# A change to a kernel

A Trainium2 kernel in raw Bass. Each change is traced through the code before it is run; then its result is given, and at the end why.

## The inputs

From the reference program:

~~~python
kernel_name = 'mk_pixart_seq_d1_seqx_r2_67aa4b'
~~~

The reference program's inputs, by name, type and shape:

~~~text
x: float32 [16, 1024, 512]
ctx_1024: float32 [16, 64, 512]
cond_1024: float32 [16, 512]
L0_xcond_Wq: float32 [512, 512]
L0_xcond_bq: float32 [512]
L0_xcond_Wkv: float32 [512, 1024]
L0_xcond_bkv: float32 [1024]
L0_xcond_Wp: float32 [512, 512]
L0_xcond_bp: float32 [512]
L0_xcond_Wss_q: float32 [512, 1024]
L0_xcond_bss_q: float32 [1024]
L0_xcond_Wss_kv: float32 [512, 1024]
L0_xcond_bss_kv: float32 [1024]
~~~

## The kernel

This version passes the check below. Parts that the changes do not touch are left out, as marked.

~~~python
from contextlib import ExitStack
import concourse.bass as bass
from concourse import mybir
ALU = mybir.AluOpType
ACT = mybir.ActivationFunctionType
F32 = mybir.dt.float32
F32R = mybir.dt.float32r
# ... lines 8 to 13 stand in the diff
TOP = 2.0 ** 14
P_UNIT = 2.0 ** 6
def adaln_cross_attention(nc, x, ctx_in, cond, Wq, bq, Wkv, bkv, Wp, bp, Wss_q, bss_q, Wss_kv, bss_kv, out):
    B, LQ, H = x.shape
    LKV = ctx_in.shape[1]
    DH = 32
    NH = H // DH
    KC = H // P
    PER = LQ // P
    TILE = 4
    UNITS = B * PER
    PAIRS = NH // 2
    HPG = P // DH
# ... lines 27 to 31 left out
    with ExitStack() as ctx:
        def sb(name, shape, dt, stack=ctx):
            return stack.enter_context(nc.sbuf_tensor(name, shape, dt))
        def psum(name, shape):
            return ctx.enter_context(nc.psum_tensor(name, shape, F32))
        def sem(name):
            return ctx.enter_context(nc.semaphore(name))
        ps_s = psum("ps_s", [P, 2, 512])
        ps_t = psum("ps_t", [P, 2, 512])
        ps_q = psum("ps_q", [P, 512])
# ... lines 42 to 47 stand in the diff
        wk_lo_all = sb("wk_lo", [P, KC, H], F32R)
        wp_hi = sb("wp_hi", [P, KC, H], F16)
        wp_lo = sb("wp_lo", [P, KC, H], F16)
        w_tmp = sb("w_tmp", [P, KC, P], F32)
        w_hi = sb("w_hi", [P, KC, H], F16)
        w_lo = sb("w_lo", [P, KC, H], F16)
        with ExitStack() as scratch:
            cx = sb("cx", [P, CT, H], F32, scratch)[:, :, :]
        k16 = sb("k16", [P, B, 2, KC, LKV], F16)
        kb = sb("kb", [P, 2, KC, 2, LKV], F16)
        v_all = sb("v_all", [P, 2, B, PAIRS, DH], F16)
        vb = sb("vb", [P, 2, PAIRS, 2, DH], F16)
# ... lines 60 to 70 left out
        scale = sb("scale", [P, 4], F32)
# ... lines 72 to 74 left out
        y = sb("y", [P, 2, H], F32)
        cur_bq = sb("cur_bq", [P, KC], F32)
        cur_sc = sb("cur_sc", [P, KC], F32)
# ... lines 78 to 86 stand in the diff
        first_rows = sb("first_rows", [P, 2, H], F32)
        pt_hi = sb("pt_hi", [P, PAIRS, P], F16)
# ... lines 89 to 99 stand in the diff
        oT_hi = sb("oT_hi", [P, KC, P], F16)
        oT_lo = sb("oT_lo", [P, KC, P], F16)
        BSSQ, BSSKV, BQ, BK, BV = 0, 2 * KC, 4 * KC, 5 * KC, 6 * KC
        row_slots = first_rows[:, :, :]
        brow = o_slot[0:7 * KC, 0:P]
        c_row = row_slots[0:B, 0, :]
# ... lines 106 to 142 left out
        squares = wk_lo_all[:, :, :]
        wp_raw = xr[:, :, :]
        ld_small, ld_ctx, ld_wv, ld_wk, ld_wq, ld_wp, ld_bp = (
# ... lines 146 to 153 stand in the diff
        bq_mm, bq_ready = sem("bq_mm"), sem("bq_ready")
        c_stats, c_mv, c_pool, cx_ready, cx_turned, c_mul, c_mod, cT_hi_done, cT_done = (
            sem(n) for n in ("c_stats", "c_mv", "c_pool", "cx_ready", "cx_turned", "c_mul", "c_mod", "cT_hi_done",
                             "cT_done"))
        wv_hi_done, wv_done, wk_hi_done, wk_done = (
            sem(n) for n in ("wv_hi_done", "wv_done", "wk_hi_done", "wk_done"))
        k_mm, k_ready, v_mm, v_hi_done, v_lo_done, v_hi_placed, v_lo_placed = (
            sem(n) for n in ("k_mm", "k_ready", "v_mm", "v_hi_done", "v_lo_done", "v_hi_placed", "v_lo_placed"))
        squared, lim_done, lim_turned, lim_topped, lim_spread, lim_copied, lim_root, lim_step, k32_done, k_hi_done = (
            sem(n) for n in ("squared", "lim_done", "lim_turned", "lim_topped", "lim_spread", "lim_copied", "lim_root",
                             "lim_step", "k32_done", "k_hi_done"))
        wp_hi_done, wp_ready, bv_spread, bv_mm, bias_ready = (
            sem(n) for n in ("wp_hi_done", "wp_ready", "bv_spread", "bv_mm", "bias_ready"))
# ... lines 167 to 174 stand in the diff
            sem(n) for n in ("bq_staged", "q_mm", "q_hi_done", "q_done"))
        kb_done, vb_done = (sem(n) for n in ("kb_done", "vb_done"))
        s_mm, mx_done, sub_done, exp_done, p_turned, pt_hi_done, pt_done = (
            sem(n) for n in ("s_mm", "mx_done", "sub_done", "exp_done", "p_turned", "pt_hi_done", "pt_done"))
        half_done, den_done, rden_done, norm_done, pv_mm, oT_hi_done, oT_done = (
            sem(n) for n in ("half_done", "den_done", "rden_done", "norm_done", "pv_mm", "oT_hi_done", "oT_done"))
        out_mm, xr_ready, y_copied, y_ready = sem("out_mm"), sem("xr_ready"), sem("y_copied"), sem("y_ready")
        SCALED_SC, EXP_SCALED, Y_UNSCALED = 8, 11, 13
        x_units = x.rearrange("b (i p) d -> (b i) p d", p=P)
        out_units = out.rearrange("b (i p) d -> (b i) p d", p=P)
        def wait(eng, s, n):
            if not isinstance(n, int) or n > 0:
                eng.wait_ge(s, n)
        def unit(b, off):
            return PER * b + off
        def exists(b, off):
            return not isinstance(b, int) or 0 <= PER * b + off < UNITS
        def upto(b, off):
            n = PER * b + off + 1
            return min(max(n, 0), UNITS) if isinstance(b, int) else n
        def batch_exists(b):
            return not isinstance(b, int) or b < B
        def every_step(eng, step, prime=None):
            if prime:
# ... lines 199 to 213 stand in the diff
                    src = v16[part][LKV * hb:LKV * (hb + 1), t % 2, :]\
                        .rearrange("p (g e d) -> p g e d", e=2, d=DH)[:, :, par, :]
                    last = copy(v_all[LKV * par:LKV * (par + 1), part, 2 * t + hb, :, :], src)
# ... lines 217 to 219 left out
        def _(sp):
            sp.dma_start(c_row, cond).then_inc(ld_small, 16)
            for at, v, n in ((BSSQ, bss_q, 2 * KC), (BSSKV, bss_kv, 2 * KC), (BQ, bq, KC), (BK, bkv, 2 * KC)):
                sp.dma_start(brow[at:at + n, :], v.rearrange("(r c) -> r c", c=P)).then_inc(ld_small, 16)
            for k in range(KC):
                sp.dma_start(wss[0][:, k, :], Wss_kv[P * k:P * (k + 1), :]).then_inc(ld_ss[k], 16)
            sp.dma_start(cx, ctx_in.rearrange("b l d -> (b l) d").rearrange("(t p) d -> p t d", p=P)).then_inc(ld_ctx, 16)
            for k in range(KC):
                sp.dma_start(wss[1][:, k, :], Wss_q[P * k:P * (k + 1), :]).then_inc(ld_ssq[k], 16)
            sp.dma_start(wv_raw, Wkv[:, H:2 * H].rearrange("(k p) n -> p k n", p=P)).then_inc(ld_wv, 16)
            sp.dma_start(wq[:, :, :], Wq.rearrange("(k p) n -> p k n", p=P)).then_inc(ld_wq, 16)
            sp.dma_start(wk_raw, Wkv[:, 0:H].rearrange("(k p) n -> p k n", p=P)).then_inc(ld_wk, 16)
            sp.dma_start(bp_row[:, :], bp.rearrange("(a n) -> a n", a=1).partition_broadcast(P)).then_inc(ld_bp, 16)
            def load_x(b, off):
                if not exists(b, off):
                    return
                wait(sp, xh_ready, unit(b, off - 3))
                sp.dma_start(x_in[:, off % 4, :], x_units[unit(b, off)]).then_inc(x_loaded[off % 4], 16)
            def load_xr(b, off):
                if not exists(b, off):
# ... lines 240 to 248 stand in the diff
            for f in range(4, 12):
                load_x(0, f)
            sp.wait_ge(wp_ready, 2)
            sp.wait_ge(bv_mm, 1)
            for i in range(PER):
                step(0, i)
            with sp.Fori(1, B - 2) as b:
                for i in range(PER):
                    step(b, i)
# ... lines 258 to 263 stand in the diff
            pool.wait_ge(id_zero, 1)
# ... lines 265 to 281 stand in the diff
                pool.tensor_scalar(cveps[:, ts], cmv[:, ts, 1], EPS, 1.0, ALU.add, ALU.mult).then_inc(c_pool, 1)
                pool.wait_ge(c_pool, 2 * half + 1)
                pool.tensor_tensor(crstd[:, ts], cveps[:, ts], half_neg[:, ts], ALU.pow).then_inc(c_pool, 1)
            def context_lo(n):
                half, m = n // KC, n % KC
# ... lines 287 to 314 stand in the diff
                    pool.tensor_scalar(xh[:, s, :], x_in[:, off % 4, :], neg_mean[:, s:s + 1], rstd[:, s:s + 1],
                                       ALU.add, ALU.mult).then_inc(xh_ready, 1)
            def residual(b, off):
                if exists(b, off):
                    s = off % 4
                    wait(pool, bias_ready, 1)
                    wait(pool, xr_loaded[s], 16 * (2 * b + off // 4 + 1))
                    pool.tensor_tensor(xr[:, s, :], xr[:, s, :], bp_row[:, :], ALU.add).then_inc(xr_ready, 1)
# ... lines 323 to 336 left out
            def add_rows(b, off):
                if exists(b, off):
                    s = off % 4
                    wait(pool, y_copied, upto(b, off))
                    wait(pool, xr_ready, upto(b, off))
                    pool.tensor_tensor(xr[:, s, :], y[:, off % 2, :], xr[:, s, :], ALU.add).then_inc(y_ready, 1)
            def half_sums(b, off):
                if exists(b, off):
                    wait(pool, exp_done, upto(b, off))
                    wait(pool, den_done, unit(b, off))
                    pool.tensor_tensor(half_den[:, :, :], pr[:, off % 2, :, 0:LKV // 2], pr[:, off % 2, :, LKV // 2:LKV],
                                       ALU.add).then_inc(half_done, 1)
# ... lines 349 to 354 left out
            def key_lo(n):
                h, m = n // KC, n % KC
                pool.wait_ge(k_hi_done, n + 1)
                pool.tensor_tensor(k16[:, BH * h:BH * (h + 1), 1, m, :], k32[n % 2].rearrange("p (b l) -> p b l", b=BH),
                                   k16[:, BH * h:BH * (h + 1), 0, m, :], ALU.subtract).then_inc(k_ready, 1)
            def limits():
                pool.wait_ge(lim_copied, 1)
# ... lines 362 to 380 stand in the diff
                for n in range(2 * KC):
                    context_lo(n)
# ... lines 383 to 386 left out
                for t in range(CT):
                    if t > 0:
                        key_lo(t - 1)
                    if t < 6:
                        layernorm(t)
                    if 5 <= t < 7:
                        scaled_wq(0, t - 3)
# ... lines 394 to 399 stand in the diff
            act.wait_ge(c_copied, 1)
            act.activation(sig_t[:, :, :], c_t[:, :, :], ACT.Exp, scale=-1.0).then_inc(c_exp, 1)
            for side in range(2):
                act.wait_ge(mod_mm, side + 1)
                banks = (ps_s, ps_v)[side]
                act.copy(mod_rows[side].rearrange("b (a n) -> b a n", a=2), banks[0:B, :, :]).then_inc(mod_copied, 1)
# ... lines 406 to 412 stand in the diff
                    return
                s = (off // 4) % 2
                cols = slice(P * (off % 4), P * (off % 4 + 1))
                wait(act, xT_turned, upto(b, off))
                if off % 4 == 0:
                    wait(act, q_mm, unit(b, off - 4))
                act.copy(xT_hi[:, s, :, cols], x_bank(b, off).rearrange("p (k n) -> p k n", k=KC))\
                   .then_inc(xT_hi_done, 1)
            def turned_o(b, off):
                if not exists(b, off):
                    return
                wait(act, pv_mm, upto(b, off))
                wait(act, out_mm, unit(b, off))
                act.copy(oT_hi[:, :, :], ps_v[:, 0, :].rearrange("p (k n) -> p k n", k=KC)).then_inc(oT_hi_done, 1)
            def key_blocks(b):
# ... lines 428 to 436 stand in the diff
                        act.wait_ge(lim_step, Y_UNSCALED)
                    wait(act, out_mm, upto(b, off))
                    wait(act, y_ready, unit(b, off - 1))
                    act.activation(y[:, off % 2, :], ps_o[:, :], ACT.Copy, scale=y_unscale[:, 0:1]).then_inc(y_copied, 1)
            def values(b):
# ... lines 442 to 451 stand in the diff
                wait(act, q_done, PER * b)
                act.copy(cur_bq[:, :], bqT[:, b, :]).then_inc(bq_staged, 1)
                wait(act, bq_staged, b + 1)
            def turned_p(b, off, h):
                if not exists(b, off):
                    return
                wait(act, p_turned, 2 * unit(b, off) + h + 1)
                if h == 0:
                    wait(act, pv_mm, unit(b, off))
                act.copy(pt_hi[:, 4 * h:4 * h + 4, :], ps_t[:, h, :].rearrange("p (g n) -> p g n", g=4))\
                   .then_inc(pt_hi_done, 1)
            def query(b, off, bank=ps_q):
                if not exists(b, off):
                    return
                s, m = (off // 4) % 2, off % 4
                wait(act, q_mm, upto(b, off))
                if m == 0:
                    wait(act, s_mm, unit(b, off - 4))
                act.activation(q_hi[:, s, m, :], bank[:, :], ACT.Identity, bias=cur_bq[:, m:m + 1]).then_inc(q_hi_done, 1)
            def sum_rows(b, off):
# ... lines 472 to 484 stand in the diff
            def scaled_wq_hi(b, m):
                if not batch_exists(b):
                    return
                wait(act, w_tmp_done, KC * b + m + 1)
# ... lines 489 to 522 stand in the diff
                act.wait_ge(lim_step, SCALED_SC)
                ks = slice(KC // 2 * part, KC // 2 * (part + 1))
                act.activation(wp_hi[:, ks, :], wp_raw[:, ks, :], ACT.Copy, scale=scale[:, 3:4]).then_inc(wp_hi_done, 1)
            def prime():
                for n in range(2 * KC):
                    act.wait_ge(c_mod, n + 1)
                    act.copy(cT_hi[n // KC][:, n % KC, :], turned[n % TURNED]).then_inc(cT_hi_done, 1)
                    if KC < n < KC + 3:
                        scaled_wq_hi(0, n - KC - 1)
                    if n == 0:
                        act.wait_ge(ld_wq, 16)
                        act.wait_ge(squared, 1)
                        act.activation(squares, wq[:, :, :], ACT.Square, accum_out=lim[:, 0:1]).then_inc(squared, 1)
                    if n == KC - 1:
                        act.wait_ge(ld_wk, 16)
                        act.wait_ge(squared, 2)
                        act.activation(squares, wk_raw, ACT.Square, accum_out=lim[:, 1:2]).then_inc(squared, 1)
                        act.wait_ge(ld_wp, 16)
                        act.wait_ge(squared, 3)
                        act.activation(squares, wp_raw, ACT.Square, accum_out=lim[:, 3:4]).then_inc(squared, 1)
                        act.copy(wk_hi, wk_raw).then_inc(wk_hi_done, 1)
                act.wait_ge(wk_done, 1)
                def row_moments(f):
                    sum_rows(0, f)
                    sum_squares(0, f)
                for t in range(CT + 1):
                    if t < CT:
                        value_hi(t)
# ... lines 551 to 556 stand in the diff
                        turned_x(0, KC)
                    if t == CT:
                        query(0, 2, first_banks[0])
                        turned_x(0, KC + 2)
                        query(0, 3, first_banks[1])
                        turned_x(0, KC + 3)
# ... lines 563 to 566 left out
                    if t < 6:
                        row_moments(t)
                    if t == 7:
                        scaled_wq_hi(0, KC - 1)
                    if 2 <= t <= KC + 1:
                        turned_x(0, t - 2)
                    if t == KC + 1:
# ... lines 574 to 580 stand in the diff
                    if t == CT - 1:
                        turned_x(0, KC + 1)
            def key_hi(n):
                h, m = n // KC, n % KC
                act.wait_ge(k32_done, n + 1)
                act.copy(k16[:, BH * h:BH * (h + 1), 0, m, :], k32[n % 2].rearrange("p (b l) -> p b l", b=BH))\
                   .then_inc(k_hi_done, 1)
            def value_hi(t):
# ... lines 589 to 593 left out
                act.activation(v16[0][:, t % 2, :], ps_s[:, t % 2, :], ACT.Copy, scale=v_scale[:, 0:1])\
                   .then_inc(v_hi_done, 1)
            def value_hi_place(t):
# ... lines 597 to 606 stand in the diff
            dve.wait_ge(c_exp, 1)
            dve.tensor_scalar(sig_t[:, :, :], sig_t[:, :, :], 1.0, None, ALU.add).then_inc(silu_step, 1)
            dve.wait_ge(silu_step, 1)
            dve.reciprocal(sig_t[:, :, :], sig_t[:, :, :]).then_inc(silu_step, 1)
            dve.wait_ge(silu_step, 2)
            dve.wait_ge(c_copied, 2)
            dve.tensor_tensor(silu_t[:, :, :], sig_t[:, :, :], c_t[:, :, :], ALU.mult).then_inc(silu_step, 1)
# ... lines 614 to 621 left out
            def modulation(side):
# ... lines 623 to 626 left out
                for part, (o_ap, plus) in enumerate(zip(outs, (1.0, 0.0))):
                    bias = bias_t[:, at + KC * part:at + KC * (part + 1)].unsqueeze(2).to_broadcast([P, KC, B])
                    dve.scalar_tensor_tensor(out=o_ap, in0=ps[:, KC * part:KC * (part + 1), :], scalar=plus,
                                             in1=bias, op0=ALU.add, op1=ALU.add).then_inc(mod_ready, 1)
            modulation(0)
            dve.tensor_copy(bv_cols, bias_t[:, BV:BV + KC].unsqueeze(2).to_broadcast([P, KC, P])).then_inc(bv_spread, 1)
            for t in range(CT):
                if t % (CT // 2) == 0:
                    dve.wait_ge(c_pool, 4 * t // CT + 2)
                dve.tensor_scalar(cx[:, t, :], cx[:, t, :], cmv[:, t, 0:1], crstd[:, t:t + 1],
# ... lines 637 to 643 stand in the diff
                                (MAX_SC + 2, all_sc_kv), (MAX_SH, sh_q[:].rearrange("p k b -> p (k b)")),
                                (MAX_SH + 1, all_sh_kv), (MAX_SH + 2, all_sh_kv), (MAX_B, bias_t[:, BQ:BQ + KC]),
                                (MAX_B + 1, bias_t[:, BK:BK + KC])):
                    dve.tensor_reduce(lim[:, at:at + 1], src, AX_X, ALU.max, apply_absolute_value=True)\
                       .then_inc(lim_done, 1)
            def limits_top():
                dve.wait_ge(lim_turned, 1)
                dve.tensor_reduce(lim_top[0:LIMS, :], ps_o[0:LIMS, 0:P], AX_X, ALU.max).then_inc(lim_topped, 1)
# ... lines 652 to 657 left out
            def scales():
# ... lines 659 to 662 left out
                dve.tensor_tensor(lim_sum[:, :], lim_sum[:, :], lim_f[:, :], ALU.mult).then_inc(lim_step, 1)
                dve.wait_ge(lim_step, 2)
                dve.scalar_tensor_tensor(out=lim_sum[:, :], in0=lim_sum[:, :], scalar=float((H * P) ** 0.5),
                                         in1=lim_all[:, MAX_B:LIMS], op0=ALU.mult, op1=ALU.add).then_inc(lim_step, 1)
# ... lines 667 to 670 left out
                dve.reciprocal(lim_sum[:, :], lim_sum[:, :]).then_inc(lim_step, 1)
# ... lines 672 to 675 left out
                dve.tensor_scalar(v_scale[:, :], scale[:, 2:3], 1.0 / P_UNIT, None, ALU.mult).then_inc(lim_step, 1)
                dve.tensor_scalar(one_sc[:, :, :], one_sc[:, :, :], scale[:, 0:1], None, ALU.mult)\
                   .then_inc(lim_step, 1)
                dve.tensor_tensor(exp_scale[:, :], scale[:, 0:1], scale[:, 1:2], ALU.mult).then_inc(lim_step, 1)
                dve.wait_ge(lim_step, 9)
                dve.reciprocal(exp_scale[:, :], exp_scale[:, :]).then_inc(lim_step, 1)
                dve.wait_ge(lim_step, 10)
                dve.tensor_scalar(exp_scale[:, :], exp_scale[:, :], DH ** -0.5, None, ALU.mult).then_inc(lim_step, 1)
                dve.tensor_tensor(y_unscale[:, :], scale[:, 2:3], scale[:, 3:4], ALU.mult).then_inc(lim_step, 1)
                dve.wait_ge(lim_step, 12)
                dve.reciprocal(y_unscale[:, :], y_unscale[:, :]).then_inc(lim_step, 1)
            def keys(n):
# ... lines 688 to 690 left out
                dve.tensor_scalar(k32[n % 2], ps_v[:, n % 2, :], bias_t[:, BK + m:BK + m + 1], scale[:, 1:2],
                                  ALU.add, ALU.mult).then_inc(k32_done, 1)
            def value_lo(t):
# ... lines 694 to 696 left out
                dve.scalar_tensor_tensor(out=v16[1][:, s, :], in0=ps_s[:, s, :], scalar=v_scale[:, 0:1],
                                         in1=v16[0][:, s, :], op0=ALU.mult, op1=ALU.subtract).then_inc(v_lo_done, 1)
# ... lines 699 to 701 left out
            def turned_x(b, off):
                if not exists(b, off):
                    return
                s = (off // 4) % 2
                cols = slice(P * (off % 4), P * (off % 4 + 1))
                wait(dve, xT_hi_done, upto(b, off))
                dve.tensor_tensor(xT_lo[:, s, :, cols], x_bank(b, off).rearrange("p (k n) -> p k n", k=KC),
                                  xT_hi[:, s, :, cols], ALU.subtract).then_inc(xT_done, 1)
            def turned_o(b, off):
                if not exists(b, off):
                    return
                wait(dve, oT_hi_done, upto(b, off))
                dve.tensor_tensor(oT_lo[:, :, :], ps_v[:, 0, :].rearrange("p (k n) -> p k n", k=KC),
                                  oT_hi[:], ALU.subtract).then_inc(oT_done, 1)
            def weight_sums(b, off):
                if exists(b, off):
                    wait(dve, half_done, upto(b, off))
                    wait(dve, rden_done, unit(b, off))
                    dve.tensor_reduce(den[:, :], half_den[:, :, :], AX_X, ALU.add).then_inc(den_done, 1)
            def denominators(b, off):
# ... lines 722 to 728 stand in the diff
                wait(dve, rden_done, upto(b, off))
                for h in range(2):
                    hs = slice(HALF * h, HALF * (h + 1))
                    dve.scalar_tensor_tensor(out=pr[:, off % 2, hs, :], in0=pr[:, off % 2, hs, :], scalar=P_UNIT,
                                             in1=rden[:, hs].unsqueeze(2).to_broadcast([P, HALF, LKV]),
                                             op0=ALU.mult, op1=ALU.mult).then_inc(norm_done, 1)
            def score_max(b, off, h):
                if exists(b, off):
                    wait(dve, s_mm, upto(b, off))
                    wait(dve, sub_done, 2 * unit(b, off))
# ... lines 739 to 741 left out
            def softmax_shift(b, off):
                if not exists(b, off):
                    return
                wait(dve, p_turned, 2 * unit(b, off - 1))
                for h in range(2):
                    hs = slice(HALF * h, HALF * (h + 1))
                    wait(dve, mx_done, 2 * unit(b, off) + h + 1)
# ... lines 749 to 751 left out
            def turned_p(b, off, h):
                if not exists(b, off):
                    return
                wait(dve, pt_hi_done, 2 * unit(b, off) + h + 1)
                dve.tensor_tensor(pt_lo[:, 4 * h:4 * h + 4, :], ps_t[:, h, :].rearrange("p (g n) -> p g n", g=4),
                                  pt_hi[:, 4 * h:4 * h + 4, :], ALU.subtract).then_inc(pt_done, 1)
            def query(b, off, bank=ps_q):
                if not exists(b, off):
                    return
                s, m = (off // 4) % 2, off % 4
                wait(dve, q_hi_done, upto(b, off))
                if m == 0:
                    wait(dve, s_mm, unit(b, off - 4))
# ... lines 765 to 778 stand in the diff
                    wp_low(i)
                normalise_p(b, i - 1)
                query(b, i + 4)
            def wp_low(part):
                dve.wait_ge(wp_hi_done, part + 1)
                ks = slice(KC // 2 * part, KC // 2 * (part + 1))
                dve.scalar_tensor_tensor(out=wp_lo[:, ks, :], in0=wp_raw[:, ks, :], scalar=scale[:, 3:4],
                                         in1=wp_hi[:, ks, :], op0=ALU.mult, op1=ALU.subtract)\
                   .then_inc(wp_ready, 1)
            def output_bias():
                dve.wait_ge(bv_mm, 1)
                dve.wait_ge(ld_bp, 16)
                dve.tensor_tensor(bp_row[:, :], ps_o[:, :], bp_row[:, :], ALU.add).then_inc(bias_ready, 1)
            def prime():
# ... lines 793 to 797 left out
                for n in range(2 * KC):
# ... lines 799 to 810 left out
                    dve.tensor_tensor(seg, seg, sh, ALU.add).then_inc(c_mod, 1)
# ... lines 812 to 830 left out
                dve.tensor_scalar(bqT[:, :, :], bqT[:, :, :], scale[:, 0:1], None, ALU.mult).then_inc(bq_ready, 1)
# ... lines 832 to 860 left out
        def _(pe):
# ... lines 862 to 930 left out
            def turn_x(b, off):
                if not exists(b, off):
                    return
                wait(pe, xh_ready, upto(b, off))
# ... lines 935 to 940 stand in the diff
            def project(b, off, bank=ps_q, spare=0):
                if not exists(b, off):
                    return
                s, m = (off // 4) % 2, off % 4
                if m == 0:
                    wait(pe, xT_done, upto(b, off + 3))
                if off % PER < 4:
                    wait(pe, w_done, KC * (b + off // PER) + m + 1)
                wait(pe, q_done, unit(b, off) - spare)
# ... lines 950 to 957 left out
            def score(b, off):
                if not exists(b, off):
                    return
                s = (off // 4) % 2
                cols = slice(P * (off % 4), P * (off % 4 + 1))
# ... lines 963 to 969 stand in the diff
                        for e in range(2):
                            rows = slice(64 * e, 64 * (e + 1))
                            last = pe.matmul(ps_s[:, e, P * m:P * (m + 1)], q[rows, s, m, cols],
                                             kb[rows, part, m, :, :].rearrange("p h l -> p (h l)"),
                                             start=(n == 0), stop=(n == 2))
                last.then_inc(s_mm, 1)
            def turn_p(b, off):
                if not exists(b, off):
                    return
                for h in range(2):
                    wait(pe, norm_done, 2 * unit(b, off) + h + 1)
                    if h == 0 and isinstance(b, int) and b == 0:
                        wait(pe, xT_done, PER)
                    wait(pe, pt_done, 2 * unit(b, off - 1) + h + 1)
                    for g in range(4):
                        pair = 4 * h + g
                        last = pe.transpose(ps_t[:, h, P * g:P * (g + 1)],
                                            pr[:, off % 2, 2 * pair:2 * pair + 2, :].rearrange("p h l -> p (h l)"),
                                            ident[:, :])
                    last.then_inc(p_turned, 1)
            def weigh(b, off):
                if not exists(b, off):
                    return
# ... lines 993 to 1000 stand in the diff
                        for e in range(2):
                            last = pe.matmul(ps_v[64 * e:64 * (e + 1), 0, P * m:P * (m + 1)],
                                             vb[:, part, 2 * m + e, :, :].rearrange("p h c -> p (h c)"),
                                             pt[:, 4 * e + m, :], start=(n == 0), stop=(n == 2))
                last.then_inc(pv_mm, 1)
            def project_out(b, off):
# ... lines 1007 to 1010 left out
                wait(pe, oT_done, upto(b, off))
                wait(pe, y_copied, unit(b, off))
# ... lines 1013 to 1015 left out
                        last = pe.matmul(ps_o[:, :], ot[:, k, :], w[:, k, :], start=(n == 0), stop=(n == 3 * KC - 1))
                        n += 1
# ... lines 1018 to 1028 stand in the diff
                value_rows(0)
                pe.wait_ge(squared, 4)
                pe.wait_ge(lim_done, 8)
                pe.transpose(ps_o[0:LIMS, 0:P], lim[:, :], ident[:, :]).then_inc(lim_turned, 1)
# ... lines 1033 to 1080 left out
~~~

## The check

Each version is built for the chip and then run in the instruction-level simulator with its race detector on. The run must end, and the outputs must be finite and agree with the reference within bounds. A version can fail by a data race, a semaphore race, a deadlock, NaN or inf, wrong values, a read of memory that it has not written, or a refusal by the build. The simulator fills memory that was never written with NaN and refuses most reads of bytes that still belong to an earlier tile.

## Change 1, to the kernel above

~~~diff
--- before.py
+++ after.py
@@ -8,6 +8,7 @@
 F16 = mybir.dt.float16
 U32 = mybir.dt.uint32
 AX_X = mybir.AxisListType.X
+AX_XY = mybir.AxisListType.XY
 P = 128
 EPS = 1e-5
 EXPONENT_BITS = 0x7F800000
@@ -42,6 +43,7 @@
         ps_o = psum("ps_o", [P, 512])
         ps_v = psum("ps_v", [P, 2, 512])
         first_banks = (ps_q, ps_o)
+        rden = ps_v[:, 1, 0:NH]
         ident = sb("ident", [P, P], F32)
         wq = sb("wq", [P, KC, H], F32)
         wk_hi_all = sb("wk_hi", [P, KC, H], F32R)
@@ -78,9 +80,8 @@
         half_neg = sb("half_neg", [P, CT], F32)
         x_in = sb("x_in", [P, 4, H], F32)
         xr = sb("xr", [P, 4, H], F32)
-        over_h = sb("over_h", [P, 2], F32)
-        var = sb("var", [P, 2], F32)
-        eps = sb("eps", [P, 1], F32)
+        k_mask = sb("k_mask", [P, 2], F32)
+        v_mask = sb("v_mask", [P, 2], F32)
         veps = sb("veps", [P, 2], F32)
         rstd = sb("rstd", [P, 2], F32)
         xh = sb("xh", [P, 2, H], F32)
@@ -89,11 +90,9 @@
         pt_lo = sb("pt_lo", [P, PAIRS, P], F16)
         mx = sb("mx", [P, NH], F32)
         den = sb("den", [P, NH], F32)
-        rden = sb("rden", [P, NH], F32)
         v_scale = sb("v_scale", [P, 1], F32)
         half_den = sb("half_den", [P, NH, LKV // 2], F32)
         junk = sb("junk", [P, H], F16)
-        row_sum = sb("row_sum", [P, 2], F32)
         row_sq = sb("row_sq", [P, 2], F32)
         neg_mean = sb("neg_mean", [P, 2], F32)
         o_slot = sb("o_slot", [P, H], F32)[:, :]
@@ -146,8 +145,8 @@
             sem(n) for n in ("ld_small", "ld_ctx", "ld_wv", "ld_wk", "ld_wq", "ld_wp", "ld_bp"))
         ld_ss = [sem(f"ld_ss{k}") for k in range(KC)]
         ld_ssq = [sem(f"ld_ssq{k}") for k in range(KC)]
-        id_zero, id_ready, consts_ready, bd_ready = (
-            sem(n) for n in ("id_zero", "id_ready", "consts_ready", "bd_ready"))
+        id_zero, id_ready, consts_ready, masks_ready = (
+            sem(n) for n in ("id_zero", "id_ready", "consts_ready", "masks_ready"))
         small_turned, c_copied, c_exp, silu_step, mod_mm, mod_copied, mod_turned, mod_ready = (
             sem(n) for n in ("small_turned", "c_copied", "c_exp", "silu_step", "mod_mm", "mod_copied", "mod_turned",
                              "mod_ready"))
@@ -167,8 +166,8 @@
         x_loaded = [sem(f"x_loaded{i}") for i in range(4)]
         xr_loaded = [sem(f"xr_loaded{i}") for i in range(4)]
         stored = [sem(f"stored{i}") for i in range(4)]
-        row_stats, mean_ready, ln_step, xh_ready, xT_turned, xT_hi_done, xT_done = (
-            sem(n) for n in ("row_stats", "mean_ready", "ln_step", "xh_ready", "xT_turned", "xT_hi_done", "xT_done"))
+        row_stats, ln_step, xh_ready, xT_turned, xT_hi_done, xT_done = (
+            sem(n) for n in ("row_stats", "ln_step", "xh_ready", "xT_turned", "xT_hi_done", "xT_done"))
         sc_staged, w_tmp_done, w_hi_done, w_done = (
             sem(n) for n in ("sc_staged", "w_tmp_done", "w_hi_done", "w_done"))
         bq_staged, q_mm, q_hi_done, q_done = (
@@ -199,15 +198,16 @@
                 prime()
             for i in range(PER):
                 step(0, i)
-            with eng.Fori(1, B - 1) as b:
+            with eng.Fori(1, B - 2) as b:
                 for i in range(PER):
                     step(b, i)
-            for i in range(PER):
-                step(B - 1, i)
+            for b in (B - 2, B - 1):
+                for i in range(PER):
+                    step(b, i)
             for i in range(4):
                 step(B, i)
         def x_bank(b, off):
-            return ps_t[:, 0, :] if isinstance(b, int) and unit(b, off) < PER else ps_v[:, 1, :]
+            return ps_t[:, 0, :] if isinstance(b, int) and unit(b, off) < PER else ps_v[:, 0, :]
         def place(copy, part, t):
             for hb in range(2):
                 for par in range(2):
@@ -240,9 +240,15 @@
                     return
                 wait(sp, stored[off % 4], 16 * (2 * b + off // 4))
                 sp.dma_start(xr[:, off % 4, :], x_units[unit(b, off)]).then_inc(xr_loaded[off % 4], 16)
+            def store(b, off):
+                if not exists(b, off):
+                    return
+                wait(sp, y_ready, upto(b, off))
+                sp.dma_start(out_units[unit(b, off)], xr[:, off % 4, :]).then_inc(stored[off % 4], 16)
             def step(b, i):
+                store(b, i - 4)
                 load_x(b, i + 12)
-                load_xr(b, i)
+                load_xr(b, i - 1)
             for f in range(4):
                 load_x(0, f)
             sp.dma_start(wp_raw, Wp.rearrange("(k p) n -> p k n", p=P)).then_inc(ld_wp, 16)
@@ -258,6 +264,10 @@
             for b in (B - 2, B - 1):
                 for i in range(PER):
                     step(b, i)
+            for i in range(4):
+                step(B, i)
+            for s in stored:
+                sp.wait_ge(s, 16 * (UNITS // 4))
         @block.gpsimd
         def _(pool):
             pool.memset(ident[:, :], 0.0).then_inc(id_zero, 1)
@@ -265,17 +275,12 @@
             pool.affine_select(out=ident[:, :], in_=ident[:, :], compare_op=ALU.not_equal, fill=1.0,
                                base=0, pattern=[[-1, P]], channel_multiplier=1).then_inc(id_ready, 1)
             pool.memset(half_neg[:, :], -0.5).then_inc(consts_ready, 1)
-            pool.memset(eps[:, :], EPS).then_inc(consts_ready, 1)
-            pool.memset(over_h[:, 0:1], -1.0 / H).then_inc(consts_ready, 1)
-            pool.memset(over_h[:, 1:2], 1.0 / H).then_inc(consts_ready, 1)
             pool.memset(one_half[:, :], 0.5).then_inc(consts_ready, 1)
             pool.memset(ones[:, :], 1.0).then_inc(consts_ready, 1)
             pool.memset(lim[:, 0:MAX_SC + 3], 0.0).then_inc(consts_ready, 1)
             pool.memset(lim[:, MAX_SC + 3:MAX_SC + 4], H ** -0.5).then_inc(consts_ready, 1)
             pool.memset(lim[:, MAX_SC + 4:LIMS], 0.0).then_inc(consts_ready, 1)
-            pool.memset(kb[:, :, :, :, :], 0.0).then_inc(bd_ready, 1)
-            pool.memset(vb[:, :, :, :, :], 0.0).then_inc(bd_ready, 1)
-            pool.wait_ge(consts_ready, 9)
+            pool.wait_ge(consts_ready, 6)
             for half in range(2):
                 ts = slice(CT // 2 * half, CT // 2 * (half + 1))
                 pool.wait_ge(c_mv, CT // 2 * (half + 1))
@@ -287,28 +292,22 @@
                 pool.wait_ge(cT_hi_done, n + 1)
                 pool.tensor_tensor(cT_lo[half][:, m, :], turned[n % TURNED], cT_hi[half][:, m, :].bitcast(F32),
                                    ALU.subtract).then_inc(cT_done, 1)
-            def mean(b, off):
-                if exists(b, off):
-                    s = off % 2
-                    wait(pool, xh_ready, unit(b, off - 1))
-                    wait(pool, row_stats, 2 * unit(b, off) + 1)
-                    pool.tensor_tensor(neg_mean[:, s:s + 1], row_sum[:, s:s + 1], over_h[:, 0:1], ALU.mult)\
-                        .then_inc(mean_ready, 1)
+            def await_rows(b, off):
+                if exists(b, off):
+                    wait(pool, row_stats, 2 * upto(b, off))
             def moments(b, off):
                 if not exists(b, off):
                     return
                 s = off % 2
-                wait(pool, row_stats, 2 * upto(b, off))
-                pool.tensor_tensor(var[:, s:s + 1], row_sq[:, s:s + 1], over_h[:, 1:2], ALU.mult).then_inc(ln_step, 1)
-                wait(pool, ln_step, 3 * unit(b, off) + 1)
-                pool.tensor_tensor(veps[:, s:s + 1], var[:, s:s + 1], eps[:, :], ALU.add).then_inc(ln_step, 1)
-                wait(pool, ln_step, 3 * unit(b, off) + 2)
+                pool.tensor_scalar(veps[:, s:s + 1], row_sq[:, s:s + 1], 1.0 / H, EPS, ALU.mult, ALU.add)\
+                    .then_inc(ln_step, 1)
+                wait(pool, ln_step, 2 * unit(b, off) + 1)
                 pool.tensor_tensor(rstd[:, s:s + 1], veps[:, s:s + 1], half_neg[:, 0:1], ALU.pow)\
                     .then_inc(ln_step, 1)
             def await_moments(b, off):
                 if exists(b, off):
                     wait(pool, xT_turned, unit(b, off - 1))
-                    wait(pool, ln_step, 3 * upto(b, off))
+                    wait(pool, ln_step, 2 * upto(b, off))
             def normalise(b, off):
                 if exists(b, off):
                     s = off % 2
@@ -362,19 +361,19 @@
                 pool.tensor_tensor(lim_f[:, :], lim_all[:, 0:MAX_SC], one_half[:, :], ALU.pow).then_inc(lim_root, 1)
             def step(b, i):
                 half_sums(b, i - 1)
-                mean(b, i + 8)
-                add_rows(b, i - 4)
-                moments(b, i + 8)
-                await_moments(b, i + 8)
-                residual(b, i - 3)
-                normalise(b, i + 8)
                 if 2 <= i <= 5:
                     scaled_wq_lo(b + 1, i - 2)
                 if 1 <= i <= 4:
                     scaled_wq(b + 1, i - 1)
+                await_rows(b, i + 9)
+                residual(b, i - 2)
+                moments(b, i + 9)
+                await_moments(b, i + 9)
+                add_rows(b, i - 4)
+                normalise(b, i + 9)
             def prime():
                 def layernorm(f):
-                    mean(0, f)
+                    await_rows(0, f)
                     moments(0, f)
                     await_moments(0, f)
                     normalise(0, f)
@@ -394,6 +393,7 @@
                 layernorm(6)
                 layernorm(7)
                 key_lo(CT - 1)
+                layernorm(8)
             every_step(pool, step, prime)
         @block.scalar
         def _(act):
@@ -406,7 +406,7 @@
             act.wait_ge(ld_wv, 16)
             act.wait_ge(mod_turned, 1)
             act.copy(wv_hi, wv_raw).then_inc(wv_hi_done, 1)
-            act.wait_ge(consts_ready, 9)
+            act.wait_ge(consts_ready, 6)
             act.activation(squares, wv_raw, ACT.Square, accum_out=lim[:, 2:3]).then_inc(squared, 1)
             def turned_x(b, off):
                 if not exists(b, off):
@@ -428,9 +428,9 @@
                 if not batch_exists(b):
                     return
                 wait(act, s_mm, PER * b)
-                for r in range(HPG):
-                    rows = slice(DH * r, DH * (r + 1))
-                    act.copy(kb[rows, :, :, r % 2, :], k16[rows, b, :, :, :]).then_inc(kb_done, 1)
+                for r in range(2):
+                    act.activation(kb[:, :, :, r, :], k16[:, b, :, :, :], ACT.Copy, scale=k_mask[:, r:r + 1])\
+                       .then_inc(kb_done, 1)
             def output(b, off):
                 if exists(b, off):
                     if isinstance(b, int) and b == 0:
@@ -442,10 +442,9 @@
                 if not batch_exists(b):
                     return
                 wait(act, pv_mm, PER * b)
-                for part in range(2):
-                    for par in range(2):
-                        rows = slice(LKV * par, LKV * (par + 1))
-                        act.copy(vb[rows, part, :, par, :], v_all[rows, part, b, :, :]).then_inc(vb_done, 1)
+                for par in range(2):
+                    act.activation(vb[:, :, :, par, :], v_all[:, :, b, :, :], ACT.Copy, scale=v_mask[:, par:par + 1])\
+                       .then_inc(vb_done, 1)
             def query_bias(b):
                 if not batch_exists(b):
                     return
@@ -472,13 +471,11 @@
                 if exists(b, off):
                     wait(act, x_loaded[off % 4], 16 * (2 * b + off // 4 + 1))
                     wait(act, row_stats, 2 * unit(b, off))
-                    wait(act, mean_ready, unit(b, off - 1))
-                    act.activation(junk[:, :], x_in[:, off % 4, :], ACT.Copy,
-                                   accum_out=row_sum[:, off % 2:off % 2 + 1]).then_inc(row_stats, 1)
+                    wait(act, xh_ready, unit(b, off - 1))
+                    act.activation(junk[:, :], x_in[:, off % 4, :], ACT.Copy, scale=-1.0 / H,
+                                   accum_out=neg_mean[:, off % 2:off % 2 + 1]).then_inc(row_stats, 1)
             def sum_squares(b, off):
                 if exists(b, off):
-                    wait(act, mean_ready, upto(b, off))
-                    wait(act, ln_step, 3 * unit(b, off - 1))
                     wait(act, row_stats, 2 * unit(b, off) + 1)
                     act.activation(junk[:, :], x_in[:, off % 4, :], ACT.Square, bias=neg_mean[:, off % 2:off % 2 + 1],
                                    accum_out=row_sq[:, off % 2:off % 2 + 1]).then_inc(row_stats, 1)
@@ -489,34 +486,29 @@
                 wait(act, q_mm, PER * (b - 1) + 4 + m + 1)
                 act.copy(w_hi[:, :, m * P:(m + 1) * P], w_tmp[:, :, :]).then_inc(w_hi_done, 1)
             def step(b, i):
-                sum_rows(b, i + 8)
                 output(b, i - 4)
-                if not (isinstance(b, int) and b == 0 and i == 0):
-                    turned_x(b, i + 7)
                 turned_o(b, i - 3)
                 turned_p(b, i - 2, 0)
                 turned_p(b, i - 2, 1)
-                sum_squares(b, i + 8)
-                if isinstance(b, int) and b == 0 and i in (0, 1):
-                    wp_high(i)
-                if 2 <= i <= 5:
-                    scaled_wq_hi(b + 1, i - 2)
-                if i == 4:
-                    query_bias(b + 1)
-                if i == 2:
-                    values(b)
-                query(b, i + 4)
-                if i == 7:
-                    key_blocks(b + 1)
+                sum_rows(b, i + 9)
                 if exists(b, i):
                     if isinstance(b, int) and b == 0 and i == 0:
                         act.wait_ge(lim_step, EXP_SCALED)
                     wait(act, sub_done, 2 * upto(b, i))
                     act.activation(pr[:, i % 2], pr[:, i % 2], ACT.Exp, scale=exp_scale[:, 0:1]).then_inc(exp_done, 1)
-                if exists(b, i - 4):
-                    s = (i - 4) % 4
-                    wait(act, y_ready, upto(b, i - 4))
-                    act.dma_start(out_units[unit(b, i - 4)], xr[:, s, :]).then_inc(stored[s], 16)
+                turned_x(b, i + 8)
+                if i == 4:
+                    query_bias(b + 1)
+                query(b, i + 4)
+                sum_squares(b, i + 9)
+                if isinstance(b, int) and b == 0 and i in (0, 1):
+                    wp_high(i)
+                if 2 <= i <= 5:
+                    scaled_wq_hi(b + 1, i - 2)
+                if i == 1:
+                    values(b)
+                if i == 7:
+                    key_blocks(b + 1)
             def wp_high(part):
                 act.wait_ge(k_mm, 2 * KC)
                 act.wait_ge(ld_wp, 16)
@@ -551,6 +543,7 @@
                     if t == CT:
                         row_moments(6)
                         row_moments(7)
+                        row_moments(8)
                     if t == 6:
                         scaled_wq_hi(0, KC - 2)
                     if t == CT - 1:
@@ -574,7 +567,7 @@
                         act.wait_ge(bq_ready, 2)
                         query_bias(0)
                         act.wait_ge(k_ready, KC)
-                        act.wait_ge(bd_ready, 2)
+                        act.wait_ge(masks_ready, 2)
                         key_blocks(0)
                     if CT - 2 <= t < CT:
                         query(0, t - CT + 2, first_banks[t % 2])
@@ -597,10 +590,13 @@
                 act.wait_ge(v_hi_done, t + 1)
                 place(act.copy, 0, t).then_inc(v_hi_placed, 1)
             every_step(act, step, prime)
-            for s in stored:
-                act.wait_ge(s, 16 * (UNITS // 4))
         @block.vector
         def _(dve):
+            dve.wait_ge(id_ready, 1)
+            dve.tensor_reduce(k_mask[:, :], ident[:].rearrange("p (a j n) -> p j a n", j=2, n=DH), AX_XY, ALU.add)\
+               .then_inc(masks_ready, 1)
+            dve.tensor_reduce(v_mask[:, :], ident[:].rearrange("p (j n) -> p j n", j=2), AX_X, ALU.add)\
+               .then_inc(masks_ready, 1)
             dve.wait_ge(small_turned, 2)
             dve.tensor_copy(c_t[:, :, :], ps_t[:, 1, 0:KC * B].rearrange("p (k b) -> p k b", k=KC)).then_inc(c_copied, 1)
             dve.tensor_copy(bias_t[:, :], ps_t[:, 0, 0:7 * KC]).then_inc(c_copied, 1)
@@ -637,7 +633,7 @@
                                   ALU.subtract, ALU.mult).then_inc(cx_ready, 1)
             def limits():
                 dve.wait_ge(mod_ready, 4)
-                dve.wait_ge(consts_ready, 9)
+                dve.wait_ge(consts_ready, 6)
                 all_sc_kv = sc_kv[:].rearrange("p k b -> p (k b)")
                 all_sh_kv = sh_kv[:].rearrange("p k b -> p (k b)")
                 for at, src in ((MAX_SC, one_sc[:].rearrange("p b k -> p (b k)")), (MAX_SC + 1, all_sc_kv),
@@ -722,7 +718,7 @@
                 if exists(b, off):
                     wait(dve, den_done, upto(b, off))
                     wait(dve, norm_done, 2 * unit(b, off))
-                    dve.reciprocal(rden[:, :], den[:, :]).then_inc(rden_done, 1)
+                    dve.reciprocal(rden, den[:, :]).then_inc(rden_done, 1)
             def normalise_p(b, off):
                 if not exists(b, off):
                     return
@@ -765,14 +761,13 @@
                 dve.scalar_tensor_tensor(out=q_lo[:, s, m, :], in0=bank[:, :], scalar=cur_bq[:, m:m + 1],
                                          in1=q_hi[:, s, m, :], op0=ALU.add, op1=ALU.subtract).then_inc(q_done, 1)
             def step(b, i):
-                if not (isinstance(b, int) and b == 0 and i == 0):
-                    turned_x(b, i + 7)
                 turned_o(b, i - 3)
                 score_max(b, i, 0)
                 score_max(b, i, 1)
                 softmax_shift(b, i)
                 turned_p(b, i - 2, 0)
                 turned_p(b, i - 2, 1)
+                turned_x(b, i + 8)
                 weight_sums(b, i - 1)
                 denominators(b, i - 1)
                 if isinstance(b, int) and b == 0 and i in (0, 1):
@@ -935,6 +930,7 @@
                 wait(pe, xT_done, unit(b, off))
                 if isinstance(b, int) and unit(b, off) >= PER:
                     wait(pe, k32_done, CT)
+                wait(pe, oT_done, upto(b, off - 11))
                 for k in range(KC):
                     last = pe.transpose(x_bank(b, off)[:, P * k:P * (k + 1)], xh[:, off % 2, P * k:P * (k + 1)], ident[:, :])
                 last.then_inc(xT_turned, 1)
@@ -963,7 +959,7 @@
                 if off % 4 == 0:
                     wait(pe, q_done, upto(b, off + 3))
                 if off % PER == 0:
-                    wait(pe, kb_done, HPG * (b + 1))
+                    wait(pe, kb_done, 2 * (b + 1))
                 wait(pe, sub_done, 2 * unit(b, off))
                 for m in range(KC):
                     for n, (q, part) in enumerate(((q_hi, 0), (q_lo, 0), (q_hi, 1))):
@@ -993,8 +989,9 @@
                 if isinstance(b, int) and b == 0:
                     wait(pe, k32_done, CT)
                 if off % PER == 0:
-                    wait(pe, vb_done, 4 * (b + off // PER + 1))
+                    wait(pe, vb_done, 2 * (b + off // PER + 1))
                 wait(pe, oT_done, unit(b, off))
+                wait(pe, xT_done, upto(b, off + 10))
                 wait(pe, pt_done, 2 * upto(b, off))
                 for m in range(KC):
                     for n, (pt, part) in enumerate(((pt_hi, 0), (pt_hi, 1), (pt_lo, 0))):
@@ -1018,11 +1015,11 @@
                 last.then_inc(out_mm, 1)
             def step(b, i):
                 score(b, i)
+                turn_p(b, i - 2)
                 project(b, i + 4)
+                turn_x(b, i + 8)
                 project_out(b, i - 3)
-                turn_x(b, i + 8)
                 weigh(b, i - 2)
-                turn_p(b, i - 1)
             def prime():
                 pe.wait_ge(cT_done, KC)
                 pe.wait_ge(wv_done, 1)
~~~

### Trace

1. Hunks in order.
- `AX_XY` is added. `rden` becomes `ps_v[:, 1, 0:NH]`.
- `over_h`, `var`, `eps`, `row_sum` and SBUF `rden` go. `k_mask` and `v_mask` [P,2] come.
- `bd_ready` becomes `masks_ready`, and `mean_ready` goes.
- `every_step` runs `Fori(1, B - 2)` and unrolls B-2 and B-1. `x_bank` moves from `ps_v` bank 1 to bank 0.
- SP takes over the stores, and `load_xr` moves to i-1. `consts_ready` goes from 9 to 6, and the memsets of `kb`, `vb` go.
- Pool: `mean` is dropped, two-op `moments`, reordered step, offset i+9, `layernorm(8)` in prime.
- ACT: masked `key_blocks` and `values`, `neg_mean` direct from the accumulator, reordered step, `values` at i==1, `row_moments(8)`.
- DVE: mask reduces, `turned_x(b, i + 8)`. PE: new waits on `oT_done` and `xT_done`, counts for `kb_done` and `vb_done`, `turn_p(b, i - 2)`.

2. Loop bounds. The `i==7` calls and `i + 8` groups fit PER=8. Offset i+9 at b=B-3, i=7 gives unit 8B-8, which exists. At b=B-2 it gives 8B, which does not, and that batch is now unrolled, so `exists` drops it. SP `i + 12` at b=B-3 gives 8B-5. Bounds hold.

3. Constants. Remaining increments are `half_neg`, `one_half`, `ones` and three `lim` memsets: 6. All three printed waits say 6.

4. Masks. `ident` viewed as (a j n), n=32, reduced over a and n, gives 1 where (p//32)%2==j. The old rows of block r went to `r % 2`, the same. `v_mask` is 1 where p//64==j, matching `LKV * par` for LKV=64. DVE first waits `id_ready`; ACT waits `masks_ready` 2 before `key_blocks(0)`. The pair r=0,1 now writes every byte of `kb`, and par=0,1 every byte of `vb`, so are the removed memsets missed? No: the masked product writes zeros there. `k16` is full-partition from `key_hi` and `key_lo`, so no NaN is multiplied. `Copy` with a [P,1] scale is already used for `wp_hi`. Two increments per batch match `2 * (b + 1)`.

5. `v_all` at the earlier `values(0)`, step 1. ACT's own places are followed by waits on its later `row_stats`. By then ACT has also waited `sub_done` from DVE step 1 and `xh_ready` 9 from the last layernorm in pool prime. Whichever of those engines placed the low part in its prime is ordered. The exact placing lines are left out.

6. `rden` in PSUM. DVE writes fp32 there, which the Trainium skill's PSUM page allows, and `normalise_p` has only one PSUM tensor input (`pr` is SBUF). Bank 1's last printed PE users are the keys; DVE drained them itself in prime before `denominators(0, 0)` at step 1. x has left that bank, and `weigh` uses bank 0. Reads wait `rden_done`; rewriting waits `norm_done`. No engine meets DVE on the bank.

7. Bank 0 shared by x and PV. PE step i: `turn_x(i+8)` waits `oT_done, upto(b, off - 11)`, so unit i-3 is drained by both ACT and DVE. Then `weigh(i-2)` waits `xT_done, upto(b, off + 10)`, so unit i+8 is drained.
- i=0, b=0: the first is zero; `k32_done` CT covers the keys.
- Middle, unit 20: it waits `oT_done` 18-style counts relative to its own step, 12-3+1=10 at unit step 12, and `weigh(10)` waits 21.
- End: `upto` clamps to UNITS.
The phrase "18-style" above is wrong; the count is 10. Starts on a bank after transposes clear only bits of finished groups.

8. Cycle through those waits? `oT_done(i-3)` needs ACT `turned_o(i-3)`, near the head of ACT step i, which needs `pv_mm` from PE step i-1 and `out_mm` from `project_out(i-4)`, also step i-1. `xT_done(i+8)` needs ACT `turned_x`, after exp(i). That needs `softmax_shift(i)`, which needs p_turned 2(i-1), given by PE `turn_p(i-2)`, issued right after `score(i)` and before `turn_x`. `turn_p(i-2)` needs `normalise_p(i-2)` from DVE step i-1. No cycle.

9. Pool order. At i=2 `scaled_wq_lo` precedes `await_rows`. It needs `w_hi_done` from ACT step 2, after `sum_squares(11)`. Those ACT items need pool work of step i-1 at latest: `sum_rows(i+9)` wants xh_ready i+8, normalised in pool step i-2, and PE `turn_x(i+8)` wants normalise(i+8), pool step i-1. It closes. `values` at i=1 waits pv_mm 8b, from PE step 1's `weigh`, whose `turned_x(9)` precedes it on ACT.

10. Layernorm buffers. `neg_mean` and `row_sq` slots of unit u are reused by u+2; `sum_rows(u+2)` waits xh_ready u+1, so normalise(u) and moments(u) are done. `ln_step` is now two per unit: 2u+1 inside, 2(u+1) after. Summing x·(-1/H) gives -mean; the skill's activation tables page says the accumulator adds fp32 results, so fp16 `junk` does not round it.

11. Prime. `row_moments(8)` at t=8 waits xh_ready 7, hence pool `layernorm(6)`. That needs row_stats 14 (just issued), xT_turned 5 (ACT drained units 4 and 5 at t=7), and `key_lo(6)` before it. `load_x(8)` wants xh_ready 5. Pool `layernorm(8)` wants xT_turned 7, available with units 0 to 6 turned. PE `turn_x(8)` then finds xh_ready 9. The exact `key_hi` call is left out; the printed lines show no cycle.

12. SP. Step i stores i-4, loads x i+12, then xr i-1. `load_xr(i-1)` waits the store of i-5, issued one step before. Pool `residual(i-2)` uses a load from SP step i-1. `add_rows(i-4)` needs nothing later from SP. SP enters its steps after wp_ready 2, DVE step 1; ACT reaches `sum_rows(12)` only at step 3. Tail: `load_xr(B, -1)` in `step(B, 0)`, `residual` at i=1, `add_rows` and the store at i=3. Each `stored[s]` reaches 16·UNITS/4, with one DMA in flight per slot.

13. Weighing. Operands are legal, counts agree and each moved access has an ordering wait. The riskiest access is `turn_x` into `ps_v[:, 0, :]`, closed by `wait(pe, oT_done, upto(b, off - 11))` and its counterpart in `weigh`. The forecast is a pass, with some doubt left in the unprinted prime lines.

Verdict before the run: it passes the check (chance of passing: 86 in 100).

### Result

The version passed the check. It also gave the right result on a Trainium2 chip.

## Why change 1 passed

A near version deadlocked:

~~~text
DeadlockException: Deadlock detected!
simulate(): machine quiescent with 6 timeline(s) still parked — deadlock:
  The program has branches, so an instruction said to be still to come may never run.
  Core 0: ACT is stuck at I-5954 (FusedRegOps, just before kernel.py:474): x_loaded0 (Sem164) is 512 and must be >= 528. Everything found on this core that adds to it has run; SP I-317 (DMACopy, kernel.py:236) is the last in program order.
[cut]
~~~

From that version to this one:

~~~diff
--- before.py
+++ after.py
@@ -199,9 +199,10 @@
             for i in range(PER):
                 step(0, i)
-            with eng.Fori(1, B - 1) as b:
+            with eng.Fori(1, B - 2) as b:
                 for i in range(PER):
                     step(b, i)
-            for i in range(PER):
-                step(B - 1, i)
+            for b in (B - 2, B - 1):
+                for i in range(PER):
+                    step(b, i)
             for i in range(4):
                 step(B, i)
~~~

The place that could most easily break is the look-ahead of nine units at the end of the register loop. `exists` returns true for any `b` that is not an int, so inside `Fori` nothing drops a unit past the end. With `PER` = 8, `sum_rows(b, i + 9)` at i=7 uses off=16. At b=B-2 that is unit 8(B-2)+16 = 8B = UNITS, which does not exist.

The near version kept `Fori(1, B - 1)`, whose last trip is b=B-2. ACT then waits for `16 * (2 * b + off // 4 + 1)` = 16(2B+1) on `x_loaded[0]`. All real loads of that slot, UNITS/4 = 2B, add only 32B. The message gives 512 and 528, so B=16: 32·16 = 512 and 16·33 = 528. It also says everything found that adds to the semaphore has run.

The passing version has `Fori(1, B - 2)`, whose last trip B-3 reaches unit 8B-8, and unrolls `for b in (B - 2, B - 1)`, where `exists` sees an int and drops unit 8B. The old `i + 8` reached only 8B-1 at b=B-2, so the old bound sufficed. The rule comes from the code, and the message confirms it. The near version on a chip: not run.

The trace in hindsight. The forecast was right. Step 2 decided it: "At b=B-2 it gives 8B, which does not, and that batch is now unrolled, so `exists` drops it", which is the near version's fault exactly. Step 7 wrote "18-style above is wrong; the count is 10" about its own slip; `upto(1, 1)` is 10, so the corrected figure stands. 

Step 5 left the placing of the low half of `v_all` to left-out lines, and step 11 left the `key_hi` call to them; step 6 spoke only of printed PE users of bank 1. The pass settles these for the simulator, and the right result on the chip shows no harm there in that run. Step 13 named the shared bank as the riskiest access, though the near run broke at the loop bound.

To carry over. When a change lengthens the look-ahead in a register loop whose existence guard works only for int indices, compute the furthest unit of the loop's last trip and compare it with the total number of units.
